# Startup LayerNorm pipelined one block ahead with ScalarE normalisation; FFN phase gets a third gate buffer, a ScalarE abs with running max, ScalarE final rounding, a fourth down-weight buffer and a new SBUF layout

A Trainium2 kernel in raw Bass for eight cores, reviewed for correctness before it was run.

## The reference

~~~python
import numpy as np
import jax
import jax.numpy as jnp
def _softmax(x, axis=-1):
    return jax.nn.softmax(x, axis=axis)
def _gelu(x):
    return jax.nn.gelu(x, approximate=True)
def _silu(x):
    return jax.nn.silu(x)
def _sigmoid(x):
    return jax.nn.sigmoid(x)
def _layernorm(x, axis=-1, eps=1e-5):
    m = jnp.mean(x, axis=axis, keepdims=True)
    v = jnp.var(x, axis=axis, keepdims=True)
    return (x - m) / jnp.sqrt(v + eps)
def _scatter_add(tgt, idx, src, axis=0):
    return tgt.at[idx].add(src)
def _segment_sum(src, seg, n):
    return jax.ops.segment_sum(src, seg, n)
kernel_name = 'mk_adaln_d1_jaxref_1024_7e81a6'
def setup_inputs(seed: int = 0):
    np.random.seed(seed)
    _w = jnp.asarray
    def _L0_attn_setup():
        import jax, jax.numpy as jnp
        import numpy as np
        K_HEADS = 16
        key = jax.random.key(seed)
        k1, k2 = jax.random.split(key)
        z = jax.random.normal(k1, (2, 2048, 1024), dtype=jnp.float32)
        W_qkv = jax.random.normal(k2, (3072, 1024), dtype=jnp.float32) * (1.0 / np.sqrt(1024))
        return {'z': z, 'W_qkv': W_qkv}
    _L0_attn_in = _L0_attn_setup()
    def _L0_ffn_setup():
        import jax, jax.numpy as jnp
        import numpy as np
        HIDDEN = 1024
        INNER = 4096
        def _weight_quant(w):
            scale = 1.0 / jnp.clip(jnp.mean(jnp.abs(w)), 1e-05)
            wq = jnp.clip(jnp.round(w * scale), -1.0, 1.0) / scale
            return w + jax.lax.stop_gradient(wq - w)
        def _act_quant(x):
            scale = 127.0 / jnp.clip(jnp.max(jnp.abs(x), axis=-1, keepdims=True), 1e-05)
            xq = jnp.clip(jnp.round(x * scale), -128.0, 127.0) / scale
            return x + jax.lax.stop_gradient(xq - x)
        def _bitlinear(x, w):
            return jnp.einsum('bsi,oi->bso', _act_quant(x), _weight_quant(w))
        key = jax.random.key(seed)
        k0, k1, k2, k3 = jax.random.split(key, 4)
        x = jax.random.normal(k0, (4, 2048, HIDDEN), dtype=jnp.float32)
        w_gate = jax.random.normal(k1, (INNER, HIDDEN), dtype=jnp.float32) / np.sqrt(HIDDEN)
        w_up = jax.random.normal(k2, (INNER, HIDDEN), dtype=jnp.float32) / np.sqrt(HIDDEN)
        w_down = jax.random.normal(k3, (HIDDEN, INNER), dtype=jnp.float32) / np.sqrt(INNER)
        return {'x': x, 'w_gate': w_gate, 'w_up': w_up, 'w_down': w_down}
    _L0_ffn_in = _L0_ffn_setup()
    _L0_c = _w((lambda *s: np.random.randn(*s).astype(np.float32) * 0.05)(8, 1024))
    _L0_wmod = _w((lambda *s: np.random.randn(*s).astype(np.float32) * 0.05)(1024, 6 * 1024) * (1024 ** -0.5))
    _d = {
        "L0_attn_z": _L0_attn_in["z"],
        "L0_attn_W_qkv": _L0_attn_in["W_qkv"],
        "L0_ffn_w_gate": _L0_ffn_in["w_gate"],
        "L0_ffn_w_up": _L0_ffn_in["w_up"],
        "L0_ffn_w_down": _L0_ffn_in["w_down"],
        "L0_c": _L0_c,
        "L0_wmod": _L0_wmod,
    }
    _x0 = _d["L0_attn_z"]
    _d["L0_attn_z"] = jax.random.normal(jax.random.fold_in(jax.random.key(seed), 1), (8, 2048, 1024), dtype=_x0.dtype)
    del _x0
    return _d
def reference(L0_attn_z, L0_attn_W_qkv, L0_ffn_w_gate, L0_ffn_w_up, L0_ffn_w_down, L0_c, L0_wmod):
    def _L0_attn_ref(z, W_qkv):
        import jax, jax.numpy as jnp
        import numpy as np
        K_HEADS = 16
        b, n, D = z.shape
        k = K_HEADS
        Dh = D // k
        qkv = jnp.einsum('bnd,ed->bne', z, W_qkv)
        qkv = qkv.reshape(b, n, k, 3, Dh).transpose(3, 0, 2, 1, 4)
        q, kk, v = (qkv[0], qkv[1], qkv[2])
        scale = 1.0 / jnp.sqrt(jnp.asarray(Dh, dtype=z.dtype))
        scores = jnp.einsum('bhnd,bhmd->bhnm', q, kk) * scale
        A = jax.nn.softmax(scores, axis=-1)
        out = jnp.einsum('bhnm,bhmd->bhnd', A, v)
        return out.transpose(0, 2, 1, 3).reshape(b, n, D)
    def _L0_ffn_ref(x, w_gate, w_up, w_down):
        import jax, jax.numpy as jnp
        import numpy as np
        HIDDEN = 1024
        INNER = 4096
        def _weight_quant(w):
            scale = 1.0 / jnp.clip(jnp.mean(jnp.abs(w)), 1e-05)
            wq = jnp.clip(jnp.round(w * scale), -1.0, 1.0) / scale
            return w + jax.lax.stop_gradient(wq - w)
        def _act_quant(x):
            scale = 127.0 / jnp.clip(jnp.max(jnp.abs(x), axis=-1, keepdims=True), 1e-05)
            xq = jnp.clip(jnp.round(x * scale), -128.0, 127.0) / scale
            return x + jax.lax.stop_gradient(xq - x)
        def _bitlinear(x, w):
            return jnp.einsum('bsi,oi->bso', _act_quant(x), _weight_quant(w))
        gate = jax.nn.silu(_bitlinear(x, w_gate))
        up = _bitlinear(x, w_up)
        return _bitlinear(gate * up, w_down)
    x = L0_attn_z
    mod = (_silu(L0_c) @ L0_wmod).reshape(L0_c.shape[0], 6, 1, -1)
    sa, ca, ga, sb, cb, gb = (mod[:, 0], mod[:, 1], mod[:, 2], mod[:, 3], mod[:, 4], mod[:, 5])
    ga = (2 * (ga >= 0) - 1) * jnp.maximum(jnp.abs(ga), 0.25)
    gb = (2 * (gb >= 0) - 1) * jnp.maximum(jnp.abs(gb), 0.25)
    h = _layernorm(x, axis=-1) * (1 + ca) + sa
    x = x + ga * _L0_attn_ref(h, L0_attn_W_qkv)
    h = _layernorm(x, axis=-1) * (1 + cb) + sb
    x = x + gb * _L0_ffn_ref(h, L0_ffn_w_gate, L0_ffn_w_up, L0_ffn_w_down)
    return x
~~~

## The kernel before

This version passed the check below.

Parts that the change does not touch are left out, as marked.

~~~python
import numpy as np
import concourse.bass as bass
import concourse.mybir as mybir
from collections import deque
from concourse.bass_utils import run_bass_kernel_spmd
F32 = mybir.dt.float32
BF16 = mybir.dt.bfloat16
I32 = mybir.dt.int32
FP8 = mybir.dt.float8e4
AF = mybir.ActivationFunctionType
ALU = mybir.AluOpType
AX = mybir.AxisListType.X
D, T, NH, DH, NI = 1024, 2048, 16, 64, 4096
NP = NH // 2
NDB = D // 128
RND = 1.5 * 2.0 ** 23
EPS = 1e-5
ROOT = float(127 << 22)
TOP = 320.0
NPT = 8
class Lane:
    def __init__(self, nc, eng, name):
        self.e = eng
        self.sem = nc.alloc_semaphore("done_" + name)
# ... lines 25 to 30 left out
    def need(self, *toks):
        for tok in toks:
            if tok is None:
                continue
            sem, val = tok
            if self.seen.get(id(sem), 0) < val:
                self.e.wait_ge(sem, val)
                self.seen[id(sem)] = val
class Flow:
    def __init__(self, nc, name):
        self.sem = nc.alloc_semaphore("dma_" + name)
        self.n = 0
    def go(self, lane, out, in_, **kw):
        lane.e.dma_start(out=out, in_=in_, **kw).then_inc(self.sem, 16)
        self.n += 16
        return (self.sem, self.n)
    def tok(self):
        return (self.sem, self.n) if self.n else None
def build_nc():
    nc = bass.Bass("TRN2", target_bir_lowering=False)
    PE, V = Lane(nc, nc.tensor, "pe"), Lane(nc, nc.vector, "dve")
    S, G = Lane(nc, nc.scalar, "act"), Lane(nc, nc.gpsimd, "pool")
    Y = Lane(nc, nc.sync, "sp")
    def din(name, shape, dt=F32):
        return nc.dram_tensor(name, shape, dt, kind="ExternalInput").ap()
# ... lines 56 to 67 left out
    bswap_d = din("bswap", [128, 128], BF16)
    cst_d = din("cst", [128, 4])
    x2_d = nc.dram_tensor("x2d", [4 * NP * 128, 512], F32, kind="Internal").ap()
    td_d = nc.dram_tensor("td", [128, 32768], FP8, kind="Internal").ap()
    out_d = nc.dram_tensor("outT", [D, T], F32, kind="ExternalOutput").ap()
    base = -(-nc.sbuf_base // 32) * 32
    KB = 1024
    def at(name, kb, shape, dt):
        return nc.alloc_sbuf_tensor_at(name, shape, dt, offset=base + int(kb * KB))[:]
    ident = at("ident", 0, [128, 128], F32)
    onesf = at("ones_f", 0.5, [128, 128], F32)
    onesb = at("ones_b", 1, [128, 128], BF16)
    bswap = at("b_swap", 1.25, [128, 128], BF16)
    cst = at("cst_s", 1.5, [128, 4], F32)
    modv = at("modv", 1.53125, [128, 48], F32)
    avec = at("avec", 1.71875, [128, 8], F32)
    bvec = at("bvec", 1.75, [128, 8], F32)
    gav = at("gav", 1.78125, [128, 8], F32)
    gbv = at("gbv", 1.8125, [128, 8], F32)
    gtmp = at("gtmp", 1.84375, [128, 16], F32)
    bns = at("bns", 1.90625, [128, 4 * 12], F32)
    bnm = at("bnm", 2.09375, [128, 8], F32)
    rstd = at("rstd", 2.125, [128, 8], F32)
    macc = at("macc", 206, [128, 96], F32)
    mstat = at("mstat", 2.34375, [128, 12], F32)
    nkm = at("nkm", 2.40625, [128, 16], F32)
    m1 = at("m1", 2.5625, [128, 16], F32)
    sc1 = at("sc1", 2.625, [128, 8], F32)
    sc2 = at("sc2", 2.65625, [128, 8], F32)
    o = 3
    tg = at("tg", o, [128, 32768], FP8)
    tu = at("tu", o + 32, [128, 32768], FP8)
    xin = [at("xin%d" % i, o + 4 * i, [128, 1024], F32) for i in range(8)]
    wm = [at("wm%d" % i, o + 32 + 4 * i, [128, 1024], F32) for i in range(6)]
    cB = at("cB", o + 56, [128, 1024], F32)
    mjunk = at("mjunk", o + 60, [128, 1024], F32)
    o = 67
    hA = at("hA", o, [128, NDB * T], BF16)
# ... lines 106 to 112 left out
    PT = [at("PT%d" % i, o + 2 * i, [128, 1024], BF16) for i in range(NPT)]
# ... lines 114 to 123 left out
    yrt = at("yrt", o + 12, [128, 512], F32)
    tdo = [at("tdo%d" % i, o + 14 + i, [128, 1024], FP8) for i in range(2)]
    Dc = at("Dc", o + 16, [128, 32], F32)
    o = 67
    x2n = at("x2n", o, [128, 2048], F32)
    lb = [at("lb%d" % i, o + 8 + i, [128, 512], BF16) for i in range(2)]
    lq = [at("lq%d" % i, o + 10 + i, [128, 512], BF16) for i in range(2)]
    hq = [at("hq%d" % i, o + 12 + 4 * i, [128, 2048], BF16) for i in range(2)]
    lmu = at("lmu", o + 20, [128, 256], F32)
    lvr = at("lvr", o + 21, [128, 256], F32)
    lrs = at("lrs", o + 22, [128, 256], F32)
    alB = [at("alB%d" % i, o + 23 + i, [128, 256], F32) for i in range(2)]
    dg1 = at("dg1", o + 25, [128, 512], F32)
    lam = at("lam", o + 27, [128, 256], F32)
    s2B = at("s2B", o + 28, [128, 256], F32)
    gmB = [at("gmB%d" % i, o + 29 + i, [128, 256], F32) for i in range(2)]
    gup = [at("gup%d" % i, 99 + 32 * i, [128, 32 * 256], F32) for i in range(2)]
    gq = [at("gq%d" % i, 99 + 32 * i, [128, 16 * 1024], BF16) for i in range(2)]
    o = 163
    sg = [at("sg%d" % i, o + 2 * i, [128, 512], F32) for i in range(2)]
    o = 189
    vq = [at("vq%d" % i, o + 2 * i, [128, 512], F32) for i in range(2)]
    mab = at("mab", o + 4, [128, 4 * 256], F32)
    dg2 = at("dg2", o + 8, [128, 512], F32)
    mab1 = at("mab1", o + 10, [128, 256], F32)
    o = 167
    dt8 = [at("dt8%d" % i, o + 4 * i, [128, 4096], FP8) for i in range(3)]
    xo = [at("xo%d" % i, o + 12 + 2 * i, [128, 512], F32) for i in range(3)]
    ot = [at("ot%d" % i, o + 18 + 2 * i, [128, 512], F32) for i in range(2)]
    psS = nc.alloc_psum_tensor("psS", [128, 2048], F32)[:]
    psV = nc.alloc_psum_tensor("psV", [128, 1024], F32)[:]
    psA, psD = psV[:, 0:512], psV[:, 512:1024]
    psP = nc.alloc_psum_tensor("psP", [128, 1024], F32)[:]
    def bankS(i):
        return psS[:, i * 512:(i + 1) * 512]
    def bankP(i):
        return psP[:, i * 512:(i + 1) * 512]
    blk = nc.Block()
    blk.__enter__()
    f_c = Flow(nc, "const")
    for dst, src in [(cst, cst_d), (ident, identf_d), (onesf, onesf_d), (onesb, onesb_d),
                     (bswap, bswap_d)]:
        f_c.go(Y, dst, src)
    t_const = f_c.go(Y, cB, bass.AP(c_d.tensor, 0, [[0, 128], [1, D]]))
    for lane in (V, S, PE, G):
        lane.need(t_const)
    t_silc = S.did(S.e.activation(cB, cB, AF.Silu))
    f_wm = [Flow(nc, "wm%d" % i) for i in range(6)]
    wm_free = [None] * 6
    wm_tok = {}
    modt = {}
    def mod_load(k):
        b = k % 6
        Y.need(wm_free[b])
        wm_tok[k] = f_wm[b].go(Y, wm[b], wmod_d[k * 128:(k + 1) * 128, :])
    mj = {"t": None}
    def mod_dot(k):
        b = k % 6
        V.need(wm_tok[k], t_silc, mj["t"])
        t = V.did(V.e.scalar_tensor_tensor(mjunk, wm[b], 1.0, cB, ALU.mult, ALU.mult,
                                           accum_out=modv[:, k:k + 1]))
        mj["t"] = wm_free[b] = modt[k] = t
    def gate_vec(dst, col):
        src = modv[:, col:col + 8]
        tq, uq = gtmp[:, 0:8], gtmp[:, 8:16]
        V.need(modt[col + 7], gate_vec_t[0])
        a = V.did(V.e.tensor_scalar(tq, src, 0.25, None, ALU.max))
        b = V.did(V.e.tensor_scalar(uq, src, -0.25, None, ALU.min))
        c_ = V.did(V.e.tensor_scalar(dst, src, 0.0, None, ALU.is_ge))
# ... lines 193 to 203 left out
    def take_bank(b=None):
        if b is None:
            b = 1 if p_one[0] else p_next[0] % 2
            p_next[0] += 1
        PE.need(p_free[b])
# ... lines 209 to 211 left out
    def job(n, needs, mm, after, cost):
        jobs.append((n, needs, mm, after))
        job_state["due"] += cost
    def run_jobs(budget):
        used = 0.0
        while used < budget:
# ... lines 218 to 228 left out
            if cur[1] == cur[0]:
                tok = PE.did(ins)
                p_free[cur[4]] = cur[3](bankP(cur[4]), tok)
                job_state["cur"] = None
        return used
    f_wqk = [Flow(nc, "wqk%d" % i) for i in range(2)]
    f_wv = Flow(nc, "wv")
    wqk_tok, wv_tok = {}, {}
    wqk_free, wv_free = [None, None], [None]
# ... lines 238 to 240 left out
    def load_wv(p):
        G.need(wv_free[0])
        wv_tok[p] = f_wv.go(G, wv, wv_d[p * 128:(p + 1) * 128, :])
    exp_tok, s_tok, av_tok = {}, {}, {}
    k_tok, q_tok, v_tok = {}, {}, {}
    sq_free = [None, None]
# ... lines 247 to 250 left out
    def job_qk(c, w, n):
        wt = wqk[c % 2]
        if w:
            dst = [Kz[c % 2][h][half(h), n * 512:(n + 1) * 512] for h in range(2)]
            reader = s_tok.get((c - 2) * 64 + 63)
        else:
            dst = [Qz[(4 * c + n) % 3][h][half(h), :] for h in range(2)]
            reader = s_tok.get((4 * c + n - 3) * 16 + 15)
        sb = sq_n[0] % 2
        sq_n[0] += 1
        st = {}
        def needs():
            PE.need(wqk_tok[c])
        def mm(i, bank):
            return PE.e.matmul(bank, wt[:, (w * 8 + i) * 128:(w * 8 + i + 1) * 128],
                               hA[:, i * T + n * 512:i * T + (n + 1) * 512],
                               start=(i == 0), stop=(i == 7)), 1.0
        def after(bank, tok):
            wqk_free[c % 2] = tok
            V.need(tok, reader)
            V.did(V.e.tensor_copy(dst[0], bank[half(0), :]))
            t = V.did(V.e.tensor_copy(dst[1], bank[half(1), :]))
            if w:
                k_tok[(c, n)] = t
            else:
                st["q"] = t
            S.need(t, sq_free[sb])
            st["sq"] = S.did(S.e.activation(sqn[sb], bank, AF.Square))
            return st["sq"]
        job(8, needs, mm, after, 8.0)
        def needs_n():
            PE.need(st["sq"])
        def mm_n(i, bank):
            return PE.e.matmul(bank, bswap, sqn[sb], start=True, stop=True), 1.0
        def after_n(bank, tok):
            sq_free[sb] = tok
            V.need(tok)
            if w:
                t = V.did(V.e.reduce_max(nkm[:, n:n + 1], bank, axis=AX))
                if n == 3:
                    V.need(t)
                    a = V.did(V.e.reduce_max(nkm[:, 4:5], nkm[:, 0:4], axis=AX))
                    V.need(a)
                    a = V.did(V.e.tensor_scalar(nkm[:, 5:6].bitcast(I32),
                                                nkm[:, 4:5].bitcast(I32), 0.5, ROOT,
                                                ALU.mult, ALU.add))
                    V.need(a)
                    km_tok[c] = V.did(V.e.tensor_scalar(nkm[:, 6 + c % 2:7 + c % 2], nkm[:, 5:6],
                                                        -1.0, None, ALU.mult))
                return t
            t = V.did(V.e.tensor_scalar(yrt.bitcast(I32), bank.bitcast(I32), 0.5, ROOT,
                                        ALU.mult, ALU.add))
            V.need(t, km_tok[c])
            col = nkm[:, 6 + c % 2:7 + c % 2]
            qz = Qz[(4 * c + n) % 3]
            V.did(V.e.tensor_scalar(qz[0][64:65, :], yrt[64:65, :], col[64:65, :], TOP,
                                    ALU.mult, ALU.add))
            q_tok[(c, n)] = V.did(V.e.tensor_scalar(qz[1][0:1, :], yrt[0:1, :], col[0:1, :], TOP,
                                                    ALU.mult, ALU.add))
            return t
        return lambda: job(1, needs_n, mm_n, after_n, 1.0)
    def job_v(p, u):
        def needs():
            PE.need(wv_tok[p])
        def mm(i, bank):
            k, db = i // 8, i % 8
            kt = 2 * u + k
            return PE.e.matmul(bank[:, k * 256:(k + 1) * 256],
                               hA[:, db * T + kt * 128:db * T + (kt + 1) * 128],
                               wv[:, db * 256:(db + 1) * 256],
                               start=(db == 0), stop=(db == 7)), 0.5
        def after(bank, tok):
            wv_free[0] = tok
            for j in range(2):
                c = 2 * p + j
                V.need(tok, av_tok.get((c - 3) * 64 + 63), ones_tok)
                dst = Vt[c % 3][:, u * 512:(u + 1) * 512].rearrange(
                    "p (k h e) -> p k h e", k=2, h=2)[:, :, :, 0:64]
                src = bank.rearrange("p (k j h e) -> p k j h e", k=2, j=2, h=2)[:, :, j, :, :]
                t = V.did(V.e.tensor_copy(dst, src))
                v_tok[(c, u)] = t
            return t
        job(16, needs, mm, after, 8.0)
    for i in range(3):
        G.did(G.e.memset(Vt[i], 1.0))
    for i in range(3):
        for h in range(2):
            G.did(G.e.memset(Qz[i][h], 0.0))
    for i in range(2):
        for h in range(2):
            ones_tok = G.did(G.e.memset(Kz[i][h], 0.0))
            G.need(ones_tok)
            row = 64 * (1 - h)
            ones_tok = G.did(G.e.memset(Kz[i][h][row:row + 1, :], 1.0))
            G.need(ones_tok)
    V.need(ones_tok)
    PE.need(ones_tok)
    load_wqk(0)
    load_wv(0)
    load_wqk(1)
    f_x = [Flow(nc, "x%d" % i) for i in range(8)]
    x_tok, x_free = {}, [None] * 8
    def x_load(t):
        Y.need(x_free[t % 8])
        x_tok[t] = f_x[t % 8].go(Y, xin[t % 8], x_d[t * 128:(t + 1) * 128, :])
    for k in range(6):
        mod_load(k)
    for t in range(4):
        x_load(t)
    for k in range(6, 16):
        mod_dot(k - 6)
        mod_load(k)
    for k in range(10, 16):
        mod_dot(k)
    V.need(modt[15])
    t_avec = V.did(V.e.tensor_scalar(avec, modv[:, 8:16], 1.0, None, ALU.add))
    for t in range(4, 8):
        x_load(t)
    bankS_free = [None] * 4
    bns_t = [None]
    for n in range(4):
        xt = []
        for i in range(4):
            t = n * 4 + i
            xs = xin[t % 8]
            V.need(x_tok[t], bns_t[0])
            V.e.bn_stats(bns[:, i * 12:i * 12 + 6], xs[:, 0:512])
            a = V.did(V.e.bn_stats(bns[:, i * 12 + 6:i * 12 + 12], xs[:, 512:1024]))
            V.need(a)
            xt.append(V.did(V.e.bn_aggr(bnm[:, 2 * i:2 * i + 2], bns[:, i * 12:i * 12 + 12])))
        bns_t[0] = xt[3]
        S.need(xt[3])
        var4 = bass.AP(bnm.tensor, 1, [[8, 128], [2, 4]])
        sd = S.did(S.e.activation(rstd[:, 0:4], var4, AF.Sqrt, bias=cst[:, 0:1]))
        V.need(sd)
        rs = V.did(V.e.reciprocal(rstd[:, 4:8], rstd[:, 0:4]))
        V.need(rs)
        for i in range(4):
            t = n * 4 + i
            xt[i] = V.did(V.e.tensor_scalar(xin[t % 8], xin[t % 8], bnm[:, 2 * i:2 * i + 1],
                                            rstd[:, 4 + i:5 + i], ALU.subtract, ALU.mult))
        PE.need(xt[3])
        last = [None, None]
        for db in range(8):
            b = db % 4
            PE.need(bankS_free[b])
            for i in range(4):
                t = n * 4 + i
                ins = PE.e.transpose(bankS(b)[:, i * 128:(i + 1) * 128],
                                     xin[t % 8][:, db * 128:(db + 1) * 128], ident)
            tp = PE.did(ins)
            dst = hA[:, db * T + n * 512:db * T + (n + 1) * 512]
            if db % 2:
                S.need(tp, t_avec)
                bankS_free[b] = last[0] = S.did(S.e.activation(
                    dst, bankS(b), AF.Identity, scale=avec[:, db:db + 1], bias=modv[:, db:db + 1]))
            else:
                V.need(tp, t_avec)
                bankS_free[b] = last[1] = V.did(V.e.tensor_scalar(
                    dst, bankS(b), avec[:, db:db + 1], modv[:, db:db + 1], ALU.mult, ALU.add))
        for i in range(4):
            x_free[(n * 4 + i) % 8] = tp
        if n < 2:
            for i in range(4):
                x_load(8 + n * 4 + i)
        if n == 0:
            for k in range(16, 22):
                mod_load(k)
        PE.need(last[0], last[1])
        norm_k = job_qk(0, 1, n)
        job_v(0, 2 * n)
        norm_k()
        job_v(0, 2 * n + 1)
        run_jobs(1e9)
    job_qk(0, 0, 0)()
    run_jobs(1e9)
    f_st = [Flow(nc, "stg%d" % i) for i in range(4)]
    st_free = [None] * 4
    st_n = [0]
    tern_tok = {}
    mean_tok = [None, None, None]
    p1_last = [None]
    f_td = [Flow(nc, "tdo%d" % i) for i in range(2)]
    bg = deque()
    def piece_mean(m, k):
        src = (wg_d, wu_d, wd_d)[m]
        st = {}
        def load():
            b = st["b"] = st_n[0] % 4
            st_n[0] += 1
            Y.need(st_free[b])
            st["t"] = f_st[b].go(Y, stg[b], src[:, k * 1024:(k + 1) * 1024])
        def red():
            b = st["b"]
            V.need(st["t"])
            st_free[b] = mean_tok[m] = V.did(V.e.reduce_sum(
                macc[:, m * 32 + k:m * 32 + k + 1], stg[b], axis=AX, apply_absolute_value=True))
        return load, [red]
    def piece_tern(m, k):
# ... lines 450 to 456 left out
        def p1():
            b = st["b"]
            G.need(st["t"], scale_tok[m])
            t = G.did(G.e.tensor_scalar(stg[b], stg[b], mstat[:, 4 * m + 1:4 * m + 2], RND,
                                        ALU.mult, ALU.add))
            G.need(t)
            st["p1"] = G.did(G.e.tensor_scalar(stg[b], stg[b], RND + 1.0, RND - 1.0,
                                               ALU.min, ALU.max))
        def p2():
            b = st["b"]
            if m < 2:
                dst = (tg, tu)[m][:, k * 1024:(k + 1) * 1024]
            else:
                dst = tdo[k % 2]
                V.need(f_td[k % 2].tok())
            V.need(st["p1"])
            if m == 0:
                V.need(x_free[7])
            t = V.did(V.e.tensor_scalar(dst, stg[b], -RND, None, ALU.add, saturate=False))
            st_free[b] = tern_tok[(m, k)] = t
            if m == 2:
# ... lines 478 to 481 left out
    def job_scale(m):
        ms = mstat[:, 4 * m:4 * m + 4]
        def needs():
            V.need(mean_tok[m])
            t = V.did(V.e.reduce_sum(ms[:, 2:3], macc[:, m * 32:(m + 1) * 32], axis=AX))
            PE.need(t)
        def mm(i, bank):
            return PE.e.matmul(bank[:, 0:1], onesf, ms[:, 2:3], start=True, stop=True), 0.5
        def after(bank, tok):
            V.need(tok)
            t = V.did(V.e.tensor_scalar(ms[:, 0:1], bank[:, 0:1], 1.0 / (NI * D), 1e-5,
                                        ALU.mult, ALU.max))
            V.need(t)
            scale_tok[m] = V.did(V.e.reciprocal(ms[:, 1:2], ms[:, 0:1]))
# ... lines 496 to 498 left out
    def piece_mod(k):
        return (lambda: mod_load(k)), [lambda: mod_dot(k)]
    def vec_b():
        V.need(modt[39])
        vb_tok[0] = V.did(V.e.tensor_scalar(bvec, modv[:, 32:40], 1.0, None, ALU.add))
    vb_tok = [None]
    gv_tok = {}
    for m in range(2):
        for k in range(32):
            bg.append(piece_mean(m, k))
    bg.append((lambda: None, [lambda: job_scale(0)]))
    for k in range(24, 48):
# ... lines 511 to 601 left out
    def norm2_stages(g):
# ... lines 603 to 692 left out
        def spread():
            b = st["b3"] = take_bank(0)
            PE.need(st["dg"])
            for k in range(4):
                ins = PE.e.matmul(bankP(b)[:, k * 128:(k + 1) * 128], onesf,
                                  dg1[:, k * 128:(k + 1) * 128], start=True, stop=True)
            ln["dg1"] = t = PE.did(ins)
            V.need(t, al_free[g % 2])
            al_tok[g] = V.did(V.e.tensor_copy(alB[g % 2], bankP(b)[:, 256:512]))
            V.need(st["h"])
            t = V.did(V.e.tensor_tensor(x3, x3, bc3(bankP(b)[:, 0:256], 8), ALU.mult))
            p_free[b] = t
            V.need(t, hq_free[g % 2])
            hq_tok[g] = ln["x2n_free"] = V.did(V.e.tensor_scalar(
                hq[g % 2], x2n, RND, RND, ALU.add, ALU.subtract))
        return [load, lambda: None, cast(0), cast(1),
                lambda: (stat(0)(), cast(2)()), lambda: (stat(1)(), cast(3)()),
# ... lines 710 to 713 left out
    for k in range(16, 24):
        mod_dot(k)
        if k < 18:
            mod_load(k + 6)
    gv_tok["a"] = gate_vec(gav, 16)
    def queue_group(c, q):
        todo = [(c, 0, q + 1)] if q < 3 else []
        if c + 1 < NP:
            todo += [(c + 1, 1, n) for n in ((0,), (1,), (2, 3), ())[q]]
            todo += [(c + 1, 0, 0)] if q == 3 else []
        more = [((c + 1) // 2, 2 * q + u) for u in range(2)] if c % 2 and c + 1 < NP else []
        norm = None
        for t in todo:
            nxt = job_qk(*t)
            if norm:
                norm()
            norm = nxt
        for i, t in enumerate(more):
            job_v(*t)
            if norm and i == 0:
                norm()
                norm = None
        if norm:
            norm()
    LAST = 32 * 16
    av_due = deque(range(LAST))
    def due(s):
        return (s // 16) * 16 + 5.5 + 0.76 * (s % 16)
    side = deque()
    step = 0
    while av_due:
        s = step
        if s < LAST:
            g, kt = s // 16, s % 16
            c, q = g // 4, g % 4
            if kt == 0:
                run_jobs(1e9)
                queue_group(c, q)
                if q == 3 and c + 2 < NP:
                    load_wqk(c + 2)
                if q == 0 and c % 2 == 0 and c + 2 < NP:
                    load_wv((c + 2) // 2)
            emit_scores(s)
            emit_exp(s)
        while av_due and due(av_due[0]) <= s and av_due[0] <= s - 2:
            emit_av(av_due.popleft())
        if s < LAST:
            run_jobs(job_state["due"] / max(1, 15 - kt))
        if s >= 31 * 16:
            if not side and (0 not in hq_tok) and not gv["done"]:
                gv["done"] = True
                p_one[0] = True
                side.extend(norm2_stages(0))
            if side:
                side.popleft()()
        bg_tick(s, 7 if (s % 16) in (0, 3, 5, 8, 11, 13) else None)
        step += 1
    while side:
        side.popleft()()
    for _ in range(30):
        bg_tick(step)
        step += 1
    run_jobs(1e9)
    gv_tok["b"] = gate_vec(gbv, 40)
    f_dt = [Flow(nc, "dt%d" % i) for i in range(3)]
    f_xo = [Flow(nc, "xo%d" % i) for i in range(3)]
    f_out = [Flow(nc, "out%d" % i) for i in range(3)]
    dt_tok, xo_tok = {}, {}
    dt_free = [None] * 3
    g_free, u_free = [None, None], [None, None]
    sg_free = [None, None]
    gup_tok = {}
    mab_tok = {}
    gq_tok = {}
    gq_free = [None, None]
    gm_tok, gm_free = {}, [None, None]
    ff = {"s2": None, "s2free": None, "vq": [None, None], "mab_free": None, "dg2": None,
          "mab1": None}
    att_end = [av_tok[LAST - 1], exp_tok[LAST - 1], st_free]
    def run_side(n):
        for _ in range(n):
            if side:
                side.popleft()()
    def emit_A(g, hook):
        gb = gup[g % 2]
        PE.need(hq_tok[g])
        if g == 0:
            PE.need(exp_tok[LAST - 1], exp_tok[LAST - 2])
        def second(i):
            b = i % 2
            V.need(st_a[i][1], st_a[i][0])
            if i == 0 and g == 0:
                V.need(av_tok[LAST - 1])
            if i == 0:
                V.need(gq_free[g % 2])
            t = V.did(V.e.tensor_tensor(gb[:, i * 512:(i + 1) * 512], sg[b], bankS(2 + b),
                                        ALU.mult))
            sg_free[b] = u_free[b] = t
            gup_tok[(g, i)] = t
            if i % 4 == 3:
                V.need(t, ff["mab_free"], f_x2[0].tok(), f_x2[1].tok())
                v = gb[:, (i - 3) * 512:(i + 1) * 512].rearrange("p (o t) -> p t o", o=8)
                mab_tok[g] = V.did(V.e.tensor_reduce(
                    mab[:, (i // 4) * 256:(i // 4 + 1) * 256], v, AX, ALU.max,
                    apply_absolute_value=True))
        st_a = {}
        for i in range(16):
            b = i % 2
            if g == 0:
                PE.need(tern_tok[(0, 2 * i + 1)], tern_tok[(1, 2 * i + 1)])
            PE.need(g_free[b])
            for o_ in range(2):
                for db in range(8):
                    w = ((2 * i + o_) * 8 + db) * 128
                    ins = PE.e.matmul(bankS(b)[:, o_ * 256:(o_ + 1) * 256], tg[:, w:w + 128],
                                      hq[g % 2][:, db * 256:(db + 1) * 256],
                                      start=(db == 0), stop=(db == 7))
            tG = PE.did(ins)
            PE.need(u_free[b])
            for o_ in range(2):
                for db in range(8):
                    w = ((2 * i + o_) * 8 + db) * 128
                    ins = PE.e.matmul(bankS(2 + b)[:, o_ * 256:(o_ + 1) * 256], tu[:, w:w + 128],
                                      hq[g % 2][:, db * 256:(db + 1) * 256],
                                      start=(db == 0), stop=(db == 7))
            tU = PE.did(ins)
            hq_free[g % 2] = tU
            V.need(tG, al_tok[g], sg_free[b])
            ty = V.did(V.e.tensor_tensor(
                sg[b].rearrange("p (o t) -> p o t", o=2),
                bankS(b).rearrange("p (o t) -> p o t", o=2), bc3(alB[g % 2], 2), ALU.mult))
            g_free[b] = al_free[g % 2] = ty
            S.need(ty)
            st_a[i] = (S.did(S.e.activation(sg[b], sg[b], AF.Silu)), tU)
            if i:
                second(i - 1)
            hook(i)
        second(15)
    def quant_stages(g):
        gb, gqb = gup[g % 2], gq[g % 2]
        st = {}
        def comb():
            V.need(mab_tok[g], ff["mab1"])
            st["m"] = ff["mab_free"] = V.did(V.e.reduce_max(
                mab1, mab.rearrange("p (j t) -> p t j", j=4), axis=AX))
        def maxT():
            b = take_bank(1)
            PE.need(st["m"])
            for k in range(2):
                ins = PE.e.transpose(bankP(b)[:, k * 128:(k + 1) * 128],
                                     mab1[:, k * 128:(k + 1) * 128], ident)
            ff["mab1"] = tp = PE.did(ins)
            V.need(tp)
            m2, s2, gm = sc2[:, 0:2], sc2[:, 2:4], sc2[:, 4:6]
            t = V.did(V.e.reduce_max(m2, bankP(b)[:, 0:256].rearrange("p (k t) -> p k t", k=2),
                                     axis=AX))
            p_free[b] = t
            V.need(t)
            t = V.did(V.e.tensor_scalar(m2, m2, EPS, None, ALU.max))
            V.need(t)
            t = V.did(V.e.reciprocal(s2, m2))
            V.need(t)
            t = V.did(V.e.tensor_scalar(s2, s2, 127.0, None, ALU.mult))
            a = V.did(V.e.tensor_mul(gm, m2, m1[:, 2 * g:2 * g + 2]))
            V.need(a, scale_tok[1], scale_tok[2])
            a = V.did(V.e.tensor_scalar(gm, gm, mstat[:, 4:5], mstat[:, 8:9], ALU.mult, ALU.mult))
            V.need(a)
            a = V.did(V.e.tensor_scalar(gm, gm, 1.0 / (127.0 * 127.0), None, ALU.mult))
            V.need(a, ff["dg2"])
            for k in range(4):
                t = V.did(V.e.tensor_scalar(dg2[:, k * 128:(k + 1) * 128], ident,
                                            sc2[:, 2 + k:3 + k], None, ALU.mult))
            st["dg"] = t
        def spread():
            b = take_bank(1)
            PE.need(st["dg"])
            for k in range(4):
                ins = PE.e.matmul(bankP(b)[:, k * 128:(k + 1) * 128], onesf,
                                  dg2[:, k * 128:(k + 1) * 128], start=True, stop=True)
            ff["dg2"] = t = PE.did(ins)
            V.need(t, gm_free[g % 2])
            st["s2"] = V.did(V.e.tensor_copy(s2B, bankP(b)[:, 0:256]))
            p_free[b] = gm_tok[g] = V.did(V.e.tensor_copy(gmB[g % 2], bankP(b)[:, 256:512]))
        def quant(i):
            def f():
                b = i % 2
                V.need(st["s2"], ff["vq"][b], f_x2[0].tok(), f_x2[1].tok())
                t = V.did(V.e.tensor_tensor(
                    vq[b].rearrange("p (o t) -> p o t", o=2),
                    gb[:, i * 512:(i + 1) * 512].rearrange("p (o t) -> p o t", o=2),
                    bc3(s2B, 2), ALU.mult))
                S.need(t)
                t = S.did(S.e.activation(vq[b], vq[b], AF.Identity, bias=cst[:, 1:2]))
                G.need(t)
                ff["vq"][b] = gq_tok[(g, i)] = G.did(G.e.tensor_scalar(
                    gqb[:, i * 1024:i * 1024 + 512], vq[b], RND, None, ALU.subtract))
            return f
        return [comb, maxT, spread] + [quant(i) for i in range(16)]
    c_n = [0]
    cp = {"fin": [None, None], "ot": [None, None]}
    def c_loads(g, dp):
        n = c_n[0]
        c_n[0] += 1
        q, off = g // 2, (g % 2) * 256
        for k in range(2):
            d = 2 * dp + k
            b = (2 * n + k) % 3
            Y.need(dt_free[b])
            if n == 0:
                Y.need(f_td[0].tok(), f_td[1].tok(), *st_free)
            dt_tok[(g, d)] = (f_dt[b].go(Y, dt8[b], td_d[:, d * 4096:(d + 1) * 4096]), b)
        b = n % 3
        Y.need(f_out[b].tok())
        src = bass.AP(x2_d.tensor, (q * NP + 2 * dp) * 128 * 512 + off,
                      [[512, 128], [128 * 512, 2], [1, 256]])
        xo_tok[(g, dp)] = (f_xo[b].go(Y, xo[b].rearrange("p (k t) -> p k t", k=2), src), b)
    def emit_C(g, hook, nxt):
        gqb = gq[g % 2]
        for dp in range(4):
            b = dp % 2
            bank = (psA, psD)[b]
            PE.need((av_free, den_free)[b][0])
            for k in range(2):
                d = 2 * dp + k
                tok, wb = dt_tok[(g, d)]
                PE.need(tok)
                for oc in range(32):
                    if k == 0 and oc % 2 == 0:
                        PE.need(gq_tok[(g, oc // 2)])
                    ins = PE.e.matmul(bank[:, k * 256:(k + 1) * 256],
                                      dt8[wb][:, oc * 128:(oc + 1) * 128],
                                      gqb[:, (oc // 2) * 1024 + (oc % 2) * 256:
                                          (oc // 2) * 1024 + (oc % 2) * 256 + 256],
                                      start=(oc == 0), stop=(oc == 31))
                    if oc == 15:
                        hook(None)
                dt_free[wb] = tC = PE.did(ins)
                hook(None)
            nxt(dp)
            V.need(tC, gm_tok[g], gv_tok["b"], cp["ot"][b])
            for k in range(2):
                d = 2 * dp + k
                t = V.did(V.e.scalar_tensor_tensor(
                    ot[b][:, k * 256:(k + 1) * 256], bank[:, k * 256:(k + 1) * 256],
                    gbv[:, d:d + 1], gmB[g % 2], ALU.mult, ALU.mult))
            (av_free, den_free)[b][0] = gm_free[g % 2] = t
            tok, xb = xo_tok[(g, dp)]
            G.need(t, tok)
            t = G.did(G.e.tensor_tensor(xo[xb], xo[xb], ot[b], ALU.add))
            cp["ot"][b] = t
            Y.need(t)
            q0 = g * 256
            dst = bass.AP(out_d.tensor, 2 * dp * 128 * T + q0, [[T, 128], [128 * T, 2], [1, 256]])
            f_out[xb].go(Y, dst, xo[xb].rearrange("p (k t) -> p k t", k=2))
        gq_free[g % 2] = tC
    def hook_A(i):
        run_side(2)
        if bg or later:
            bg_tick(step + 6 * hook_n[0], 5 if bg else None)
            run_jobs(1e9)
            hook_n[0] += 1
# ... lines 975 to 978 left out
    def mixed(a, b):
        a, b = deque(a), deque(b)
        while a or b:
            if a:
                side.append(a.popleft())
            if b:
                side.append(b.popleft())
    def next_loads(g):
        def nxt(dp):
# ... lines 988 to 996 left out
    emit_A(1, hook_A)
    while bg or later:
        hook_A(0)
    c_loads(0, 0)
    for g in range(1, 8):
        drain_side()
        mixed(quant_stages(g), norm2_stages(g + 2) if g + 2 < 8 else [])
        emit_C(g - 1, lambda _: run_side(1), next_loads(g - 1))
        if g < 7:
# ... lines 1006 to 1013 left out
def kernel(L0_attn_z, L0_attn_W_qkv, L0_ffn_w_gate, L0_ffn_w_up, L0_ffn_w_down,
# ... lines 1015 to 1018 left out
    B = z.shape[0]
    ac = np.ascontiguousarray
    W = np.asarray(L0_attn_W_qkv, f32).reshape(NP, 2, 3, DH, NDB, 128)
    W = W.transpose(2, 0, 5, 4, 1, 3).reshape(3, NP, 128, NDB, 128)
# ... lines 1023 to 1032 left out
    shared = {
# ... lines 1034 to 1037 left out
        "cst": np.tile(np.array([[EPS, RND, -RND, 0.0]], f32), (128, 1)),
# ... lines 1039 to 1053 left out
~~~

## The change

The change shortens the kernel's start and takes load off VectorE and GpSimd in the FFN. Statistics and normalisation of token block n+1 are issued before the projections of block n, normalisation becomes one ScalarE affine with bias `-mu*rstd`, and the first Q projection joins the first K projection with its norm step deferred until the K maximum exists. In the FFN the strided abs-max reduction becomes a ScalarE `Abs` plus a contiguous `tensor_max`, with `sg` tripled to cover the longer chain. The last rounding step moves to ScalarE, and `dt8` grows to four buffers so that down-projection weights are prefetched a full pair ahead.

~~~diff
--- before.py
+++ after.py
@@ -86,9 +86,9 @@
     gbv = at("gbv", 1.8125, [128, 8], F32)
     gtmp = at("gtmp", 1.84375, [128, 16], F32)
     bns = at("bns", 1.90625, [128, 4 * 12], F32)
     bnm = at("bnm", 2.09375, [128, 8], F32)
-    rstd = at("rstd", 2.125, [128, 8], F32)
+    rstd = at("rstd", 2.125, [128, 12], F32)
     macc = at("macc", 206, [128, 96], F32)
     mstat = at("mstat", 2.34375, [128, 12], F32)
     nkm = at("nkm", 2.40625, [128, 16], F32)
     m1 = at("m1", 2.5625, [128, 16], F32)
@@ -139,18 +139,18 @@
     gmB = [at("gmB%d" % i, o + 29 + i, [128, 256], F32) for i in range(2)]
     gup = [at("gup%d" % i, 99 + 32 * i, [128, 32 * 256], F32) for i in range(2)]
     gq = [at("gq%d" % i, 99 + 32 * i, [128, 16 * 1024], BF16) for i in range(2)]
     o = 163
-    sg = [at("sg%d" % i, o + 2 * i, [128, 512], F32) for i in range(2)]
+    sg = [at("sg%d" % i, (o, o + 2, o + 35)[i], [128, 512], F32) for i in range(3)]
     o = 189
     vq = [at("vq%d" % i, o + 2 * i, [128, 512], F32) for i in range(2)]
-    mab = at("mab", o + 4, [128, 4 * 256], F32)
-    dg2 = at("dg2", o + 8, [128, 512], F32)
-    mab1 = at("mab1", o + 10, [128, 256], F32)
+    mab = at("mab", o + 4, [128, 512], F32)
+    mab1 = at("mab1", o + 6, [128, 256], F32)
+    dg2 = at("dg2", o + 7, [128, 512], F32)
+    ot = [at("ot%d" % i, o + 11 + 2 * i, [128, 512], F32) for i in range(2)]
     o = 167
-    dt8 = [at("dt8%d" % i, o + 4 * i, [128, 4096], FP8) for i in range(3)]
-    xo = [at("xo%d" % i, o + 12 + 2 * i, [128, 512], F32) for i in range(3)]
-    ot = [at("ot%d" % i, o + 18 + 2 * i, [128, 512], F32) for i in range(2)]
+    dt8 = [at("dt8%d" % i, o + 4 * i, [128, 4096], FP8) for i in range(4)]
+    xo = [at("xo%d" % i, o + 16 + 2 * i, [128, 512], F32) for i in range(3)]
     psS = nc.alloc_psum_tensor("psS", [128, 2048], F32)[:]
     psV = nc.alloc_psum_tensor("psV", [128, 1024], F32)[:]
     psA, psD = psV[:, 0:512], psV[:, 512:1024]
     psP = nc.alloc_psum_tensor("psP", [128, 1024], F32)[:]
@@ -266,9 +266,9 @@
                                hA[:, i * T + n * 512:i * T + (n + 1) * 512],
                                start=(i == 0), stop=(i == 7)), 1.0
         def after(bank, tok):
             wqk_free[c % 2] = tok
-            V.need(tok, reader)
+            V.need(tok, reader, ones_tok)
             V.did(V.e.tensor_copy(dst[0], bank[half(0), :]))
             t = V.did(V.e.tensor_copy(dst[1], bank[half(1), :]))
             if w:
                 k_tok[(c, n)] = t
@@ -342,10 +342,8 @@
             G.need(ones_tok)
             row = 64 * (1 - h)
             ones_tok = G.did(G.e.memset(Kz[i][h][row:row + 1, :], 1.0))
             G.need(ones_tok)
-    V.need(ones_tok)
-    PE.need(ones_tok)
     load_wqk(0)
     load_wv(0)
     load_wqk(1)
     f_x = [Flow(nc, "x%d" % i) for i in range(8)]
@@ -356,41 +354,36 @@
     for k in range(6):
         mod_load(k)
     for t in range(4):
         x_load(t)
-    for k in range(6, 16):
-        mod_dot(k - 6)
-        mod_load(k)
-    for k in range(10, 16):
-        mod_dot(k)
-    V.need(modt[15])
-    t_avec = V.did(V.e.tensor_scalar(avec, modv[:, 8:16], 1.0, None, ALU.add))
-    for t in range(4, 8):
-        x_load(t)
     bankS_free = [None] * 4
     bns_t = [None]
-    for n in range(4):
-        xt = []
+    stat_t, norm_t = {}, {}
+    def stats(n):
         for i in range(4):
-            t = n * 4 + i
-            xs = xin[t % 8]
-            V.need(x_tok[t], bns_t[0])
+            xs = xin[(n * 4 + i) % 8]
+            V.need(x_tok[n * 4 + i], bns_t[0])
             V.e.bn_stats(bns[:, i * 12:i * 12 + 6], xs[:, 0:512])
             a = V.did(V.e.bn_stats(bns[:, i * 12 + 6:i * 12 + 12], xs[:, 512:1024]))
             V.need(a)
-            xt.append(V.did(V.e.bn_aggr(bnm[:, 2 * i:2 * i + 2], bns[:, i * 12:i * 12 + 12])))
-        bns_t[0] = xt[3]
-        S.need(xt[3])
+            a = V.did(V.e.bn_aggr(bnm[:, 2 * i:2 * i + 2], bns[:, i * 12:i * 12 + 12]))
+        S.need(a)
         var4 = bass.AP(bnm.tensor, 1, [[8, 128], [2, 4]])
+        mu4 = bass.AP(bnm.tensor, 0, [[8, 128], [2, 4]])
         sd = S.did(S.e.activation(rstd[:, 0:4], var4, AF.Sqrt, bias=cst[:, 0:1]))
-        V.need(sd)
+        V.need(sd, norm_t.get(n - 1))
         rs = V.did(V.e.reciprocal(rstd[:, 4:8], rstd[:, 0:4]))
         V.need(rs)
+        bns_t[0] = stat_t[n] = V.did(V.e.scalar_tensor_tensor(
+            rstd[:, 8:12], mu4, -1.0, rstd[:, 4:8], ALU.mult, ALU.mult))
+    def normalize(n):
+        S.need(stat_t[n])
         for i in range(4):
-            t = n * 4 + i
-            xt[i] = V.did(V.e.tensor_scalar(xin[t % 8], xin[t % 8], bnm[:, 2 * i:2 * i + 1],
-                                            rstd[:, 4 + i:5 + i], ALU.subtract, ALU.mult))
-        PE.need(xt[3])
+            xs = xin[(n * 4 + i) % 8]
+            norm_t[n] = S.did(S.e.activation(xs, xs, AF.Identity, scale=rstd[:, 4 + i:5 + i],
+                                             bias=rstd[:, 8 + i:9 + i]))
+    def turn(n):
+        PE.need(norm_t[n])
         last = [None, None]
         for db in range(8):
             b = db % 4
             PE.need(bankS_free[b])
@@ -399,9 +392,9 @@
                 ins = PE.e.transpose(bankS(b)[:, i * 128:(i + 1) * 128],
                                      xin[t % 8][:, db * 128:(db + 1) * 128], ident)
             tp = PE.did(ins)
             dst = hA[:, db * T + n * 512:db * T + (n + 1) * 512]
-            if db % 2:
+            if db % 2 or db == 4:
                 S.need(tp, t_avec)
                 bankS_free[b] = last[0] = S.did(S.e.activation(
                     dst, bankS(b), AF.Identity, scale=avec[:, db:db + 1], bias=modv[:, db:db + 1]))
             else:
@@ -412,18 +405,44 @@
             x_free[(n * 4 + i) % 8] = tp
         if n < 2:
             for i in range(4):
                 x_load(8 + n * 4 + i)
-        if n == 0:
+        if n == 1:
             for k in range(16, 22):
                 mod_load(k)
         PE.need(last[0], last[1])
+    def project(n):
         norm_k = job_qk(0, 1, n)
+        if n == 0:
+            norm_q[0] = job_qk(0, 0, 0)
         job_v(0, 2 * n)
         norm_k()
         job_v(0, 2 * n + 1)
         run_jobs(1e9)
-    job_qk(0, 0, 0)()
+    norm_q = [None]
+    for k in range(6, 12):
+        mod_dot(k - 6)
+        mod_load(k)
+    for t in range(4, 8):
+        x_load(t)
+    stats(0)
+    normalize(0)
+    for k in range(12, 16):
+        mod_dot(k - 6)
+        mod_load(k)
+    for k in range(10, 16):
+        mod_dot(k)
+    V.need(modt[15])
+    t_avec = V.did(V.e.tensor_scalar(avec, modv[:, 8:16], 1.0, None, ALU.add))
+    turn(0)
+    for n in range(4):
+        if n < 3:
+            stats(n + 1)
+            normalize(n + 1)
+        project(n)
+        if n < 3:
+            turn(n + 1)
+    norm_q[0]()
     run_jobs(1e9)
     f_st = [Flow(nc, "stg%d" % i) for i in range(4)]
     st_free = [None] * 4
     st_n = [0]
@@ -774,15 +793,15 @@
         bg_tick(step)
         step += 1
     run_jobs(1e9)
     gv_tok["b"] = gate_vec(gbv, 40)
-    f_dt = [Flow(nc, "dt%d" % i) for i in range(3)]
+    f_dt = [Flow(nc, "dt%d" % i) for i in range(4)]
     f_xo = [Flow(nc, "xo%d" % i) for i in range(3)]
     f_out = [Flow(nc, "out%d" % i) for i in range(3)]
     dt_tok, xo_tok = {}, {}
-    dt_free = [None] * 3
+    dt_free = [None] * 4
     g_free, u_free = [None, None], [None, None]
-    sg_free = [None, None]
+    sg_free = [None, None, None]
     gup_tok = {}
     mab_tok = {}
     gq_tok = {}
     gq_free = [None, None]
@@ -798,25 +817,30 @@
         gb = gup[g % 2]
         PE.need(hq_tok[g])
         if g == 0:
             PE.need(exp_tok[LAST - 1], exp_tok[LAST - 2])
+            V.need(f_x2[0].tok(), f_x2[1].tok())
         def second(i):
             b = i % 2
             V.need(st_a[i][1], st_a[i][0])
-            if i == 0 and g == 0:
-                V.need(av_tok[LAST - 1])
             if i == 0:
                 V.need(gq_free[g % 2])
-            t = V.did(V.e.tensor_tensor(gb[:, i * 512:(i + 1) * 512], sg[b], bankS(2 + b),
-                                        ALU.mult))
-            sg_free[b] = u_free[b] = t
+            gs = gb[:, i * 512:(i + 1) * 512]
+            t = V.did(V.e.tensor_tensor(gs, sg[i % 3], bankS(2 + b), ALU.mult))
+            u_free[b] = t
             gup_tok[(g, i)] = t
-            if i % 4 == 3:
-                V.need(t, ff["mab_free"], f_x2[0].tok(), f_x2[1].tok())
-                v = gb[:, (i - 3) * 512:(i + 1) * 512].rearrange("p (o t) -> p t o", o=8)
-                mab_tok[g] = V.did(V.e.tensor_reduce(
-                    mab[:, (i // 4) * 256:(i // 4 + 1) * 256], v, AX, ALU.max,
-                    apply_absolute_value=True))
+            S.need(t)
+            st_b[i] = S.did(S.e.activation(sg[i % 3], gs, AF.Abs))
+        def third(i):
+            V.need(st_b[i])
+            if i == 0:
+                V.need(ff["mab_free"])
+                t = V.did(V.e.tensor_copy(mab, sg[i % 3]))
+            else:
+                V.need(mab_tok[g])
+                t = V.did(V.e.tensor_max(mab, mab, sg[i % 3]))
+            sg_free[i % 3] = mab_tok[g] = t
+        st_b = {}
         st_a = {}
         for i in range(16):
             b = i % 2
             if g == 0:
@@ -837,26 +861,29 @@
                                       hq[g % 2][:, db * 256:(db + 1) * 256],
                                       start=(db == 0), stop=(db == 7))
             tU = PE.did(ins)
             hq_free[g % 2] = tU
-            V.need(tG, al_tok[g], sg_free[b])
+            V.need(tG, al_tok[g], sg_free[i % 3])
             ty = V.did(V.e.tensor_tensor(
-                sg[b].rearrange("p (o t) -> p o t", o=2),
+                sg[i % 3].rearrange("p (o t) -> p o t", o=2),
                 bankS(b).rearrange("p (o t) -> p o t", o=2), bc3(alB[g % 2], 2), ALU.mult))
             g_free[b] = al_free[g % 2] = ty
             S.need(ty)
-            st_a[i] = (S.did(S.e.activation(sg[b], sg[b], AF.Silu)), tU)
+            st_a[i] = (S.did(S.e.activation(sg[i % 3], sg[i % 3], AF.Silu)), tU)
             if i:
                 second(i - 1)
+            if i > 1:
+                third(i - 2)
             hook(i)
         second(15)
+        third(14)
+        third(15)
     def quant_stages(g):
         gb, gqb = gup[g % 2], gq[g % 2]
         st = {}
         def comb():
             V.need(mab_tok[g], ff["mab1"])
-            st["m"] = ff["mab_free"] = V.did(V.e.reduce_max(
-                mab1, mab.rearrange("p (j t) -> p t j", j=4), axis=AX))
+            st["m"] = ff["mab_free"] = V.did(V.e.tensor_max(mab1, mab[:, 0:256], mab[:, 256:512]))
         def maxT():
             b = take_bank(1)
             PE.need(st["m"])
             for k in range(2):
@@ -896,18 +923,18 @@
             p_free[b] = gm_tok[g] = V.did(V.e.tensor_copy(gmB[g % 2], bankP(b)[:, 256:512]))
         def quant(i):
             def f():
                 b = i % 2
-                V.need(st["s2"], ff["vq"][b], f_x2[0].tok(), f_x2[1].tok())
+                V.need(st["s2"], ff["vq"][b])
                 t = V.did(V.e.tensor_tensor(
                     vq[b].rearrange("p (o t) -> p o t", o=2),
                     gb[:, i * 512:(i + 1) * 512].rearrange("p (o t) -> p o t", o=2),
                     bc3(s2B, 2), ALU.mult))
                 S.need(t)
                 t = S.did(S.e.activation(vq[b], vq[b], AF.Identity, bias=cst[:, 1:2]))
-                G.need(t)
-                ff["vq"][b] = gq_tok[(g, i)] = G.did(G.e.tensor_scalar(
-                    gqb[:, i * 1024:i * 1024 + 512], vq[b], RND, None, ALU.subtract))
+                S.need(t)
+                ff["vq"][b] = gq_tok[(g, i)] = S.did(S.e.activation(
+                    gqb[:, i * 1024:i * 1024 + 512], vq[b], AF.Identity, bias=cst[:, 2:3]))
             return f
         return [comb, maxT, spread] + [quant(i) for i in range(16)]
     c_n = [0]
     cp = {"fin": [None, None], "ot": [None, None]}
@@ -916,9 +943,9 @@
         c_n[0] += 1
         q, off = g // 2, (g % 2) * 256
         for k in range(2):
             d = 2 * dp + k
-            b = (2 * n + k) % 3
+            b = (2 * n + k) % 4
             Y.need(dt_free[b])
             if n == 0:
                 Y.need(f_td[0].tok(), f_td[1].tok(), *st_free)
             dt_tok[(g, d)] = (f_dt[b].go(Y, dt8[b], td_d[:, d * 4096:(d + 1) * 4096]), b)
~~~

## The check

The check is the build for the chip, then a run in the instruction-level simulator with its race detector on. The run must end, and the outputs must be finite and agree with the reference within bounds. The ways it can end:

A. it passes
B. a data race: two accesses to the same memory (SBUF, PSUM or DRAM) that nothing orders, a PSUM bank conflict among them
C. a semaphore race: a wait that different increments can meet, or an increment or clear that is not ordered with a wait and can change what the wait sees
D. deadlock or hang: instructions wait on each other for ever, whether the build finds the cycle, the simulator stops, or the run times out
E. NaN or inf turns up in an output or on the way
F. wrong values: finite, but they differ from the reference by more than the check allows
G. a read of memory that was never written or still holds another tile's data, or an access out of bounds
H. the build refuses the kernel: no space, an operand or instruction that the hardware rules do not allow, or a check of the builder such as low-precision accumulation
I. the chip stops the program with an error

## The review, before the run

**Deferred Q norm (least trusted).** `job_qk` picks `sb = sq_n[0] % 2` when it is called. The calls now run K0→0, Q0→1, K1→0, K2→1, K3→0. Q0's norm matmul is held in `norm_q[0]` until after K3. K2's `Square` therefore overwrites `sqn[1]` first, because `sq_free[1]` is still `None`.
- There is no race. PE has already waited for K2's square, in K2's own norm, before it reads `sqn[1]` for Q0.
- The value is wrong: queries 0..511 of heads 0 and 1 get a shift from |k(1024+j)| instead of |q(j)|.
- That value feeds only the extra Qz row `yrt*col + TOP`, multiplied by a row of ones in Kz. It is one constant per query over all keys, so softmax cancels it.
- Range: both norms are about 8, roughly 5.5 to 11, and kmax is about 11. Assuming the hidden exp applies the reference's 1/8 scale, the exponent moves by at most about 8 around a cap of 40. fp32 and bf16 overflow near 88. This is a genuine slip, but output error should stay at rounding level.

**Startup buffers.**
- `rstd[:,4:12]`: rewritten by V only after `V.need(sd, norm_t.get(n - 1))`, so S has finished reading the old scale and bias.
- `rstd[:,0:4]`: S waits for `a`, which follows the previous reciprocal in V order.
- `bnm`, `bns`: guarded by `bns_t[0] = stat_t[n]`; the Sqrt read is covered by `V.need(sd)`.
- `xin`: DMA→V stats→S normalise (`S.need(stat_t[n])`)→PE (`PE.need(norm_t[n])`)→`x_free`→next load. Blocks n and n+1 use different halves. Loads 8..15 are issued in `turn(0)` and `turn(1)`, before `stats(2)` and `stats(3)`.
- `wm`: every `mod_load(k)` follows `mod_dot(k-6)`, including 16..21 in `turn(1)`.
- `bankS`: S takes db 1,3,4,5,7 and V takes 0,2,6. `last` holds db 7 and db 6, which cover all evacuations.
- `ones_tok`: `after` in both `job_qk` and `job_v` now waits for it on V, and PE gets it transitively through `k_tok`, `q_tok` and `v_tok`.

**SBUF map (KB).** `rstd` ends at 2.172, below `mstat`. `sg` is at 163–167 and 198–200, `dt8` 167–183, `xo` 183–189, `vq` 189–193, `mab` 193–195, `mab1` 195–196, `dg2` 196–198, `ot` 200–204, `macc` 206. Apart from `gup` and `gq`, which share bytes block by block, nothing live together overlaps among the visible tiles.
- Attention leftovers: V waits for `f_x2` at the start of `emit_A(0)`, and `tG` follows all attention matmuls on PE. The removed `av_tok` wait is thus implied.
- `ot` may cover the old `tdo`. Y waits for `f_td` and `st_free` before the first `dt8` load, and `tC` depends on that load.
- All `f_x2` stores must be emitted before `emit_A(0)`. The `while av_due` loop, which ends before it, suggests this, but the code is hidden.

**emit_A.** `sg[i%3]` is reused at i after `third(i-3)`, emitted in iteration i-1. S `Abs` waits for the product, and V `third` waits for `st_b`. `third(13)` runs at i=15, then 14 and 15 follow. `third(0)` for the next group is emitted at i=2, after at least two hooks. `comb` heads the side queue, so `mab_free` should be set by then. Halves of `mab` are the two o's, and `comb` combines them correctly.

**Quantisation.** `cst[:,2:3]` is -RND; the subtraction is exact and the bf16 integers are exact. S waits for its own previous step, and `ff["vq"]` and `gq_tok` are S tokens.

**dt8.** `(2n+k) % 4` matches four flows and four `dt_free` entries. Each reuse waits for the readers of pair n-2.

**Deadlock and semaphores.** Every wait names a token emitted earlier, so program order always progresses. Apart from `f_c`, whose six transfers are waited for by their total, each DMA flow has one transfer per slot outstanding.

**Build.** `AF.Abs` and `tensor_max` are new calls here, and both are ordinary.

A 0.80, B 0.06, C 0.01, D 0.02, E 0.02, F 0.05, G 0.01, H 0.03, I 0.00

Forecast: A

## The result

The version produced NaN or inf.

~~~text
NonfiniteError: dt.float32@psS_set:[[2048, 128], [1, 1024]]_acted has 64 nonfinite elements, 0.048828125%
~~~

## The repair

A later version passed the same check. Against the failing version:

~~~diff
--- before.py
+++ after.py
@@ -406,25 +406,25 @@
         if n < 2:
             for i in range(4):
                 x_load(8 + n * 4 + i)
         if n == 1:
             for k in range(16, 22):
                 mod_load(k)
         PE.need(last[0], last[1])
     def project(n):
         norm_k = job_qk(0, 1, n)
-        if n == 0:
-            norm_q[0] = job_qk(0, 0, 0)
         job_v(0, 2 * n)
         norm_k()
+        norm_q = job_qk(0, 0, 0) if n == 3 else None
         job_v(0, 2 * n + 1)
+        if norm_q:
+            norm_q()
         run_jobs(1e9)
-    norm_q = [None]
     for k in range(6, 12):
         mod_dot(k - 6)
         mod_load(k)
     for t in range(4, 8):
         x_load(t)
     stats(0)
     normalize(0)
     for k in range(12, 16):
         mod_dot(k - 6)
@@ -435,20 +435,18 @@
     t_avec = V.did(V.e.tensor_scalar(avec, modv[:, 8:16], 1.0, None, ALU.add))
     turn(0)
     for n in range(4):
         if n < 3:
             stats(n + 1)
             normalize(n + 1)
         project(n)
         if n < 3:
             turn(n + 1)
-    norm_q[0]()
-    run_jobs(1e9)
     f_st = [Flow(nc, "stg%d" % i) for i in range(4)]
     st_free = [None] * 4
     st_n = [0]
     tern_tok = {}
     mean_tok = [None, None, None]
     p1_last = [None]
     f_td = [Flow(nc, "tdo%d" % i) for i in range(2)]
     bg = deque()
     def piece_mean(m, k):
~~~

## Why

**The fault.** `project(0)` calls `norm_q[0] = job_qk(0, 0, 0)`, and `norm_q[0]()` is called only after the loop over `project`. The scratch slot is fixed when `job_qk` is called, by `sb = sq_n[0] % 2`. The calls run K0, Q0, K1, K2, K3 and take slots 0, 1, 0, 1, 0.

K2 (`job_qk(0, 1, 2)`) therefore squares into `sqn[1]` while Q0's squares there are still unread. The guard `S.need(t, sq_free[sb])` does not stop it. `sq_free[sb] = tok` is set only when a norm matmul is emitted, and Q0's has not been, so `sq_free[1]` is still `None`.

Q0's norm then reads K2's squares. No race is reported, because PE has already waited for K2's square in K2's own norm. Queries j = 0..511 of the first head pair get the shift `TOP - kmax*|k(1024+j)|` instead of `TOP - kmax*|q(j)|`.

**Why it overflows.** With its own norm, a score plus shift cannot exceed about `TOP`, since q·k ≤ |q|·kmax. With the reference's scale of 1/8 that is an exponent of 40. With a foreign norm the bound is gone, and the inputs decide.

The inputs are not independent. `W_qkv` is drawn with `k2` from `jax.random.split(key)`, and `L0_attn_z` with `fold_in(jax.random.key(seed), 1)`. Under JAX's partitionable threefry these are the same key and the draws agree by flat index (not run). Then, in batch 0, W row e, for e below 2048, is token e divided by 32.

Token e has one projection entry near 1024/32 = 32, where the others are near 1. By the reshape, rows 0..63 are q of head 0 and rows 64..127 are k of head 0. So in head 0 queries 0..63 and keys 64..127 have norms near 33, and kmax is near 33.

Query n against key 64+n scores about 32·32 = 1024:
- right shift: 320 − 33·33 ≈ −770, exponent about 32;
- wrong shift, with an ordinary key norm near 8: 320 − 33·8 ≈ 56, exponent about 135. fp32 exp overflows near 88.7.

Head 0 has 64 such pairs, all in keys 0..127 and queries 0..511; head 1's, queries 192..255 against keys 256..319, fall in a later key block. The message counts exactly 64 nonfinite elements in a [128, 1024] activation over `psS`, that is 64/131072 = 0.048828125%. A NaN in a query column would spoil all 128 keys of it, and a NaN in a key would spoil a whole row of queries. A count of 64 points to single overflowing pairs.

**The repair.** `norm_q = job_qk(0, 0, 0) if n == 3 else None`, placed after `norm_k()`, makes the order K0, K1, K2, K3, Q0 with slots 0, 1, 0, 1, 0. Q0 squares into `sqn[0]`, whose last reader, K2's norm, has set `sq_free[0]`. No later square comes before `norm_q()` reads it. K3's norm stays ahead in the queue, so `km_tok[0]` exists.

This restores the right value and so cures the fault. Removing `norm_q = [None]`, the trailing `norm_q[0]()` and its `run_jobs(1e9)` is bookkeeping of the move. The rest of the change, FFN included, stands untouched in the version that passed.

**Not settled.** The exp's scale and the layout of the 1024 columns are in lines left out, and the key identity depends on the JAX version. The overwrite follows from printed code; the path to 64 rests on the exact count.

## On a chip

The fault would be there on a chip too: the overwrite is in program order and needs no race, so the first 512 queries of the first head pair get the wrong shift whatever runs it. With these inputs exp of about 135 is beyond fp32's range, and if ScalarE returns inf there, an infinite weight would reach the softmax sums. This rests on the code and on the arithmetic above; no chip run is shown.

## The review in hindsight

The review found the exact fault, down to `sq_free[1]` still being `None` and K2 overwriting `sqn[1]`. It then dismissed it with "Range: both norms are about 8, roughly 5.5 to 11, and kmax is about 11."

That treats tokens and weights as independent draws, which was not checked. `setup_inputs` prints both derivations: `k2` from `split(key)`, and `fold_in(jax.random.key(seed), 1)` for the replaced `L0_attn_z`. Comparing them, or computing max|q| and max|k| from the inputs, should have shown, if the key identity above holds, norms near 33 and an exponent near 135.

"softmax cancels it" holds in exact arithmetic only. The row exists to keep exp in range, through q·k ≤ |q|·kmax, and that guarantee needs the query's own norm. Once the review knew the norm was foreign, the overflow guard was gone. The remaining safety was a claim about data, yet E got 0.02.

## What to carry to other kernels

When a consumer is deferred past other users of a rotating scratch buffer, write out the slot of every call and check that the reader is emitted before the slot comes round again and that the next writer waits for it. A guard recorded when the reader is emitted cannot protect a reader that has not been emitted, and a race detector stays silent when the overwrite is properly ordered. A softmax shift cancels in exact arithmetic but is also the overflow guard, so a wrong shift must be judged against the real extremes of the inputs, not a typical norm.
